# On-chip one-hot lookup of the first four embedding fields, with a reordered field list and a merged task schedule

A Trainium2 kernel in raw Bass, reviewed for correctness before it was run.

## The reference

~~~python
import numpy as np
import jax
import jax.numpy as jnp
def _softmax(x, axis=-1):
    return jax.nn.softmax(x, axis=axis)
def _gelu(x):
    return jax.nn.gelu(x, approximate=True)
def _silu(x):
    return jax.nn.silu(x)
def _sigmoid(x):
    return jax.nn.sigmoid(x)
def _layernorm(x, axis=-1, eps=1e-05):
    m = jnp.mean(x, axis=axis, keepdims=True)
    v = jnp.var(x, axis=axis, keepdims=True)
    return (x - m) / jnp.sqrt(v + eps)
def _scatter_add(tgt, idx, src, axis=0):
    return tgt.at[idx].add(src)
def _segment_sum(src, seg, n):
    return jax.ops.segment_sum(src, seg, n)
kernel_name = 'mk_dlrm_tower_d1_rec_r8_53db66'
def setup_inputs(seed: int=0):
    np.random.seed(seed)
    _w = jnp.asarray
    def _rec_inputs():
        import jax
        import jax.numpy as jnp
        _tk = jax.random.key(seed)
        dense_ctx = jax.random.normal(jax.random.fold_in(_tk, 190), (512, 16), jnp.float32)
        ids = jnp.stack([jax.random.randint(jax.random.fold_in(_tk, 200 + f), (512,), 0, v, jnp.int32) for f, v in enumerate([1000, 125000, 1000, 125000, 125000, 1250, 1000, 1250, 1000, 1000, 1250, 1000, 12500, 1250, 12500, 1250, 1250, 12500, 1250, 12500, 1000, 1250, 12500, 12500, 1000, 1000, 1000, 1250, 1250, 1250, 1000, 12500])], axis=1)
        tbl_0 = 0.05 * jax.random.normal(jax.random.fold_in(_tk, 500 + 0), (1000, 64), jnp.float32)
        tbl_1 = 0.05 * jax.random.normal(jax.random.fold_in(_tk, 500 + 1), (125000, 64), jnp.float32)
        tbl_2 = 0.05 * jax.random.normal(jax.random.fold_in(_tk, 500 + 2), (1000, 64), jnp.float32)
        tbl_3 = 0.05 * jax.random.normal(jax.random.fold_in(_tk, 500 + 3), (125000, 64), jnp.float32)
        tbl_4 = 0.05 * jax.random.normal(jax.random.fold_in(_tk, 500 + 4), (125000, 64), jnp.float32)
        tbl_5 = 0.05 * jax.random.normal(jax.random.fold_in(_tk, 500 + 5), (1250, 64), jnp.float32)
        tbl_6 = 0.05 * jax.random.normal(jax.random.fold_in(_tk, 500 + 6), (1000, 64), jnp.float32)
        tbl_7 = 0.05 * jax.random.normal(jax.random.fold_in(_tk, 500 + 7), (1250, 64), jnp.float32)
        tbl_8 = 0.05 * jax.random.normal(jax.random.fold_in(_tk, 500 + 8), (1000, 64), jnp.float32)
        tbl_9 = 0.05 * jax.random.normal(jax.random.fold_in(_tk, 500 + 9), (1000, 64), jnp.float32)
        tbl_10 = 0.05 * jax.random.normal(jax.random.fold_in(_tk, 500 + 10), (1250, 64), jnp.float32)
        tbl_11 = 0.05 * jax.random.normal(jax.random.fold_in(_tk, 500 + 11), (1000, 64), jnp.float32)
        tbl_12 = 0.05 * jax.random.normal(jax.random.fold_in(_tk, 500 + 12), (12500, 64), jnp.float32)
        tbl_13 = 0.05 * jax.random.normal(jax.random.fold_in(_tk, 500 + 13), (1250, 64), jnp.float32)
        tbl_14 = 0.05 * jax.random.normal(jax.random.fold_in(_tk, 500 + 14), (12500, 64), jnp.float32)
        tbl_15 = 0.05 * jax.random.normal(jax.random.fold_in(_tk, 500 + 15), (1250, 64), jnp.float32)
        tbl_16 = 0.05 * jax.random.normal(jax.random.fold_in(_tk, 500 + 16), (1250, 64), jnp.float32)
        tbl_17 = 0.05 * jax.random.normal(jax.random.fold_in(_tk, 500 + 17), (12500, 64), jnp.float32)
        tbl_18 = 0.05 * jax.random.normal(jax.random.fold_in(_tk, 500 + 18), (1250, 64), jnp.float32)
        tbl_19 = 0.05 * jax.random.normal(jax.random.fold_in(_tk, 500 + 19), (12500, 64), jnp.float32)
        tbl_20 = 0.05 * jax.random.normal(jax.random.fold_in(_tk, 500 + 20), (1000, 64), jnp.float32)
        tbl_21 = 0.05 * jax.random.normal(jax.random.fold_in(_tk, 500 + 21), (1250, 64), jnp.float32)
        tbl_22 = 0.05 * jax.random.normal(jax.random.fold_in(_tk, 500 + 22), (12500, 64), jnp.float32)
        tbl_23 = 0.05 * jax.random.normal(jax.random.fold_in(_tk, 500 + 23), (12500, 64), jnp.float32)
        tbl_24 = 0.05 * jax.random.normal(jax.random.fold_in(_tk, 500 + 24), (1000, 64), jnp.float32)
        tbl_25 = 0.05 * jax.random.normal(jax.random.fold_in(_tk, 500 + 25), (1000, 64), jnp.float32)
        tbl_26 = 0.05 * jax.random.normal(jax.random.fold_in(_tk, 500 + 26), (1000, 64), jnp.float32)
        tbl_27 = 0.05 * jax.random.normal(jax.random.fold_in(_tk, 500 + 27), (1250, 64), jnp.float32)
        tbl_28 = 0.05 * jax.random.normal(jax.random.fold_in(_tk, 500 + 28), (1250, 64), jnp.float32)
        tbl_29 = 0.05 * jax.random.normal(jax.random.fold_in(_tk, 500 + 29), (1250, 64), jnp.float32)
        tbl_30 = 0.05 * jax.random.normal(jax.random.fold_in(_tk, 500 + 30), (1000, 64), jnp.float32)
        tbl_31 = 0.05 * jax.random.normal(jax.random.fold_in(_tk, 500 + 31), (12500, 64), jnp.float32)
        _rk = jax.random.fold_in(_tk, 7)
        W_top1 = 0.0441942 * jax.random.normal(jax.random.fold_in(_tk, 801), (512, 512), jnp.float32)
        W_top2 = 0.0441942 * jax.random.normal(jax.random.fold_in(_tk, 802), (512, 256), jnp.float32)
        W_top3 = 0.0625 * jax.random.normal(jax.random.fold_in(_tk, 803), (256, 1), jnp.float32)
        b_top1 = jnp.zeros((512,), jnp.float32)
        b_top2 = jnp.zeros((256,), jnp.float32)
        return (dense_ctx, ids, tbl_0, tbl_1, tbl_2, tbl_3, tbl_4, tbl_5, tbl_6, tbl_7, tbl_8, tbl_9, tbl_10, tbl_11, tbl_12, tbl_13, tbl_14, tbl_15, tbl_16, tbl_17, tbl_18, tbl_19, tbl_20, tbl_21, tbl_22, tbl_23, tbl_24, tbl_25, tbl_26, tbl_27, tbl_28, tbl_29, tbl_30, tbl_31, W_top1, b_top1, W_top2, b_top2, W_top3)
    dense_ctx, ids, tbl_0, tbl_1, tbl_2, tbl_3, tbl_4, tbl_5, tbl_6, tbl_7, tbl_8, tbl_9, tbl_10, tbl_11, tbl_12, tbl_13, tbl_14, tbl_15, tbl_16, tbl_17, tbl_18, tbl_19, tbl_20, tbl_21, tbl_22, tbl_23, tbl_24, tbl_25, tbl_26, tbl_27, tbl_28, tbl_29, tbl_30, tbl_31, W_top1, b_top1, W_top2, b_top2, W_top3 = _rec_inputs()
    def _L0_rec_setup():
        import jax, jax.numpy as jnp
        import numpy as np
        BATCH = 1024
        NUM_FIELDS = 32
        EMBED_DIM = 64
        NUM_IX = NUM_FIELDS * (NUM_FIELDS - 1) // 2
        key = jax.random.key(seed)
        kx, kk = jax.random.split(key)
        x = jax.random.normal(kx, (BATCH, NUM_FIELDS, EMBED_DIM), dtype=jnp.float32)
        fan = EMBED_DIM + EMBED_DIM
        limit = float(np.sqrt(6.0 / fan))
        kernel = jax.random.uniform(kk, (EMBED_DIM, NUM_IX, EMBED_DIM), dtype=jnp.float32, minval=-limit, maxval=limit)
        return {'x': x, 'kernel': kernel}
    _L0_rec_all = _L0_rec_setup()
    _L0_rec_in = {k: v for k, v in _L0_rec_all.items() if k in ('kernel',)}
    del _L0_rec_all
    return {'dense_ctx': dense_ctx, 'ids': ids, 'tbl_0': tbl_0, 'tbl_1': tbl_1, 'tbl_2': tbl_2, 'tbl_3': tbl_3, 'tbl_4': tbl_4, 'tbl_5': tbl_5, 'tbl_6': tbl_6, 'tbl_7': tbl_7, 'tbl_8': tbl_8, 'tbl_9': tbl_9, 'tbl_10': tbl_10, 'tbl_11': tbl_11, 'tbl_12': tbl_12, 'tbl_13': tbl_13, 'tbl_14': tbl_14, 'tbl_15': tbl_15, 'tbl_16': tbl_16, 'tbl_17': tbl_17, 'tbl_18': tbl_18, 'tbl_19': tbl_19, 'tbl_20': tbl_20, 'tbl_21': tbl_21, 'tbl_22': tbl_22, 'tbl_23': tbl_23, 'tbl_24': tbl_24, 'tbl_25': tbl_25, 'tbl_26': tbl_26, 'tbl_27': tbl_27, 'tbl_28': tbl_28, 'tbl_29': tbl_29, 'tbl_30': tbl_30, 'tbl_31': tbl_31, 'W_top1': W_top1, 'b_top1': b_top1, 'W_top2': W_top2, 'b_top2': b_top2, 'W_top3': W_top3, 'L0_rec_kernel': _L0_rec_in['kernel']}
def reference(dense_ctx, ids, tbl_0, tbl_1, tbl_2, tbl_3, tbl_4, tbl_5, tbl_6, tbl_7, tbl_8, tbl_9, tbl_10, tbl_11, tbl_12, tbl_13, tbl_14, tbl_15, tbl_16, tbl_17, tbl_18, tbl_19, tbl_20, tbl_21, tbl_22, tbl_23, tbl_24, tbl_25, tbl_26, tbl_27, tbl_28, tbl_29, tbl_30, tbl_31, W_top1, b_top1, W_top2, b_top2, W_top3, L0_rec_kernel):
    import jax
    import jax.numpy as jnp
    def _L0_rec_ref(x, kernel):
        import jax, jax.numpy as jnp
        import numpy as np
        BATCH = 1024
        NUM_FIELDS = 32
        EMBED_DIM = 64
        NUM_IX = NUM_FIELDS * (NUM_FIELDS - 1) // 2
        num_fields = x.shape[1]
        row, col = np.triu_indices(num_fields, k=1)
        p = x[:, row]
        q = x[:, col]
        out = jnp.einsum('bni,oni,bno->bn', p, kernel, q)
        return out
    e = jnp.stack([tbl_0[ids[:, 0]], tbl_1[ids[:, 1]], tbl_2[ids[:, 2]], tbl_3[ids[:, 3]], tbl_4[ids[:, 4]], tbl_5[ids[:, 5]], tbl_6[ids[:, 6]], tbl_7[ids[:, 7]], tbl_8[ids[:, 8]], tbl_9[ids[:, 9]], tbl_10[ids[:, 10]], tbl_11[ids[:, 11]], tbl_12[ids[:, 12]], tbl_13[ids[:, 13]], tbl_14[ids[:, 14]], tbl_15[ids[:, 15]], tbl_16[ids[:, 16]], tbl_17[ids[:, 17]], tbl_18[ids[:, 18]], tbl_19[ids[:, 19]], tbl_20[ids[:, 20]], tbl_21[ids[:, 21]], tbl_22[ids[:, 22]], tbl_23[ids[:, 23]], tbl_24[ids[:, 24]], tbl_25[ids[:, 25]], tbl_26[ids[:, 26]], tbl_27[ids[:, 27]], tbl_28[ids[:, 28]], tbl_29[ids[:, 29]], tbl_30[ids[:, 30]], tbl_31[ids[:, 31]]], axis=1)
    z = _L0_rec_ref(e, L0_rec_kernel)
    z = z.reshape(z.shape[0], -1)
    h = jnp.concatenate([z, dense_ctx], axis=1)
    h = jnp.maximum(h @ W_top1 + b_top1, 0.0)
    h = jnp.maximum(h @ W_top2 + b_top2, 0.0)
    y = h @ W_top3
    return y
_drawn_inputs = setup_inputs
def setup_inputs(seed=0):
    import zlib
    import numpy as np
    out = dict(_drawn_inputs(seed))
    spreads = {'b_top1': (0.0, 0.1), 'b_top2': (0.0, 0.1)}
    factors = {'tbl_0': 2.78, 'tbl_17': 2.683}
    for name, (base, spread) in spreads.items():
        noise = np.random.default_rng([zlib.crc32(name.encode()), seed]).standard_normal(out[name].shape)
        drawn = base * np.exp(spread * noise) if base else spread * noise
        out[name] = jnp.asarray(drawn.astype(out[name].dtype))
    for name, factor in factors.items():
        out[name] = (out[name] * factor).astype(out[name].dtype)
    return out
~~~

## The kernel before

This version passed the check below.

~~~python
import numpy as np
import concourse.bass as bass
from concourse import mybir
from contextlib import ExitStack
B, F, D = 512, 32, 64
P = 128
BT = B // P
NK = F // 2
DENSE, H1, H2 = 16, 512, 256
TILES = [(k, j) for k in range(NK) for j in range(k + 1)]
FIRST = [k * (k + 1) // 2 for k in range(NK + 1)]
NT = len(TILES)
TG = 4
NG = NT // TG
GW = TG * P
W_SLOTS = 4
RAW_SLOTS = 3
P_SLOTS = 4
X_SLOTS = 3
ROW_SLOTS = 16
DVE_GROUPS = 18
U_SLOTS = 3
GROUPS, GROUP = 4, P // 4
BANKS = 4
def z_units():
    tiles, spare, bank, used, turn = [], [], 0, [0] * GROUPS, 0
    for k, j in TILES:
        sides = (1,) if j == k else (0, 1)
        size = 1 if j == k else 2
        for retry in range(2):
            units, now, at = [], list(used), turn
            for side in sides:
                open_groups = [(at + i) % GROUPS for i in range(GROUPS) if now[(at + i) % GROUPS] + size <= GROUP]
                if open_groups:
                    grp = open_groups[0]
                    units.append((side, bank, grp, now[grp]))
                    now[grp] += size
                    at = (grp + 1) % GROUPS
            if len(units) == len(sides):
                break
            spare += [(bank, grp, row) for grp in range(GROUPS) for row in range(used[grp], GROUP)]
            bank, used, turn = bank + 1, [0] * GROUPS, 0
        used, turn = now, at
        tiles.append(units)
    spare += [(bank, grp, row) for grp in range(GROUPS) for row in range(used[grp], GROUP)]
    assert bank == BANKS - 1 and len(spare) == DENSE
    return tiles, spare
Z_UNITS, DENSE_ROWS = z_units()
LAST_TILE = {(q, grp): m for m in range(NT) for _, q, grp, _ in Z_UNITS[m]}
BANK_FULL = [max(LAST_TILE[q, grp] for grp in range(GROUPS)) + 1 for q in range(BANKS)]
DENSE_GROUPS = sorted({(q, grp) for q, grp, _ in DENSE_ROWS})
def lead(k):
    return min(k, 4) if k < 7 else 7
def plan():
    weights = [[] for _ in range(NT + 1)]
    fields = [[] for _ in range(NT + 1)]
    banks = [[] for _ in range(NT + 1)]
    for g in range(NG):
        weights[max(0, TG * (g - W_SLOTS + 1) + 1)].append(g)
    for k in range(NK):
        fields[FIRST[k] - lead(k)].append(k)
    for q in range(BANKS - 1):
        banks[BANK_FULL[q] + 2].append(q)
    return weights, fields, banks
WEIGHTS_AT, FIELDS_AT, BANKS_AT = plan()
def pool_groups():
    after = [[] for _ in range(NK)]
    for g in range(min(DVE_GROUPS, NG), NG):
        after[NK - 1].append(g)
    return after
POOL_GROUPS_AFTER = pool_groups()
def tower(nc, ids, tables, kp, w1, b1, w2, b2, w3, dense_t, ident, ones, dense_sel, out):
    f32, f32r, i32 = mybir.dt.float32, mybir.dt.float32r, mybir.dt.int32
    ALU, ACT = mybir.AluOpType, mybir.ActivationFunctionType
    with ExitStack() as ctx:
        def sb(name, shape, dt=f32):
            return ctx.enter_context(nc.sbuf_tensor(name, shape, dt))
        def pb(name, shape):
            return ctx.enter_context(nc.psum_tensor(name, shape, f32))
        def sem(name):
            return ctx.enter_context(nc.semaphore(name))
        idx = sb("idx", [P, BT, F], i32)
        rows = sb("rows", [P, ROW_SLOTS, BT, 2, D])
        ident_sb = sb("ident_sb", [P, P])
        ones_sb = sb("ones_sb", [P, 2 * GROUP])
        dense_sel_sb = sb("dense_sel_sb", [DENSE, len(DENSE_GROUPS), GROUP])
        dense_sb = sb("dense_sb", [DENSE, B])
        e_split = sb("e_split", [P, 2, 2, B], f32r)
        x = sb("x", [P, X_SLOTS, 2, 2, B], f32r)
        e_pair = sb("e_pair", [P, NK, B])
        raw = sb("raw", [P, RAW_SLOTS, 2, GW])
        k_high = sb("k_high", [P, 2, GW], f32r)
        k_low = sb("k_low", [P, 2, GW], f32r)
        w_a = sb("w_a", [P, W_SLOTS, GW], f32r)
        w_b = sb("w_b", [P, W_SLOTS, GW], f32r)
        prod = sb("prod", [P, P_SLOTS, 2, B])
        z = sb("z", [P, 4, B])
        w1_sb = sb("w1_sb", [P, 4, H1])
        w2_sb = sb("w2_sb", [P, H1 // P, H2])
        w3_sb = sb("w3_sb", [P, H2 // P])
        b1_sb = sb("b1_sb", [P, H1 // P])
        b2_sb = sb("b2_sb", [P, H2 // P])
        h1 = sb("h1", [P, H1 // P, B])
        h2 = sb("h2", [P, H2 // P, B])
        y = sb("y", [1, B])
        u_ps = pb("u_ps", [P, U_SLOTS, 2, B])
        t_ps = pb("t_ps", [P, B])
        z_ps = pb("z_ps", [P, B])
        banks_ps = u_ps[:].rearrange("p a b n -> p (a b) n")
        h1_ps, h2_ps = banks_ps[:, 0:4, :], banks_ps[:, 4:6, :]
        ids_in = sem("ids_in")
        consts_in = sem("consts_in")
        mlp_in = sem("mlp_in")
        gathered = [sem(f"gathered_{k}") for k in range(NK)]
        raw_in = [sem(f"raw_in_{s}") for s in range(RAW_SLOTS)]
        low_placed = [sem(f"low_placed_{s}") for s in range(W_SLOTS)]
        k_high_done = sem("k_high_done")
        k_low_dve = sem("k_low_dve")
        k_low_pool = sem("k_low_pool")
        high_placed = sem("high_placed")
        transposed = sem("transposed")
        e_done = sem("e_done")
        e_low_done = sem("e_low_done")
        x_placed = [sem(f"x_placed_{s}") for s in range(X_SLOTS)]
        u_done = sem("u_done")
        prod_done = sem("prod_done")
        summed = sem("summed")
        bank_out = sem("bank_out")
        h1_acc = sem("h1_acc")
        h1_done = sem("h1_done")
        h2_acc = sem("h2_acc")
        h2_done = sem("h2_done")
        y_acc = sem("y_acc")
        y_done = sem("y_done")
        stored = sem("stored")
        block = ctx.enter_context(nc.Block())
        def k_low_done(g):
            return k_low_dve if g < DVE_GROUPS else k_low_pool
        def k_low_count(g):
            return g + 1 if g < DVE_GROUPS else g + 1 - DVE_GROUPS
        def weights_low(engine, arith, g):
            engine.wait_ge(k_high_done, g + 1)
            if g >= 2:
                engine.wait_ge(low_placed[(g - 2) % W_SLOTS], 32 * ((g - 2) // W_SLOTS + 1))
            arith.tensor_tensor(k_low[:, g % 2, :], raw[:, g // 2 % RAW_SLOTS, g % 2, :],
                                k_high[:, g % 2, :], ALU.subtract).then_inc(k_low_done(g), 1)
        @block.sync
        def _(sp):
            sp.dma_start(idx[:], ids.rearrange("(t p) f -> p t f", p=P)).then_inc(ids_in, 16)
            def load_raw(n):
                if n >= RAW_SLOTS:
                    last = 2 * (n - RAW_SLOTS) + 1
                    sp.wait_ge(k_low_done(last), k_low_count(last))
                    sp.wait_ge(high_placed, last + 1)
                sp.dma_start(raw[:, n % RAW_SLOTS, :, :].rearrange("p a n -> p (a n)"),
                             kp[:, 2 * GW * n:2 * GW * (n + 1)]).then_inc(raw_in[n % RAW_SLOTS], 16)
            load_raw(0)
            sp.dma_start(ident_sb[:], ident).then_inc(consts_in, 16)
            sp.dma_start(ones_sb[:], ones).then_inc(consts_in, 16)
            sp.dma_start(dense_sel_sb[:], dense_sel).then_inc(consts_in, 16)
            sp.dma_start(dense_sb[:], dense_t).then_inc(consts_in, 16)
            for n in range(1, RAW_SLOTS):
                load_raw(n)
            def place_weights(g):
                slot = g % W_SLOTS
                if g >= W_SLOTS:
                    sp.wait_ge(u_done, TG * (g - W_SLOTS + 1))
                sp.wait_ge(k_low_done(g), k_low_count(g))
                sp.dma_start(w_a[D:P, slot, :].bitcast(f32),
                             k_low[0:D, g % 2, :].bitcast(f32)).then_inc(low_placed[slot], 16)
                sp.dma_start(w_b[0:D, slot, :].bitcast(f32),
                             k_low[D:P, g % 2, :].bitcast(f32)).then_inc(low_placed[slot], 16)
                if g % 2 == 1 and g // 2 + RAW_SLOTS < NG // 2:
                    load_raw(g // 2 + RAW_SLOTS)
            def place_fields(k):
                slot = k % X_SLOTS
                if k >= X_SLOTS:
                    sp.wait_ge(u_done, FIRST[k - X_SLOTS + 1])
                sp.wait_ge(e_low_done, k + 1)
                for half in (slice(0, D), slice(D, P)):
                    for side, own in enumerate((slice(0, D), slice(D, P))):
                        sp.dma_start(x[half, slot, side, :, :].bitcast(f32),
                                     e_split[own, k % 2, :, :].bitcast(f32)).then_inc(x_placed[slot], 16)
            for m in range(NT):
                for g in WEIGHTS_AT[m]:
                    place_weights(g)
                for k in FIELDS_AT[m]:
                    place_fields(k)
                if m == 8:
                    sp.dma_start(w1_sb[:], w1.rearrange("(q p) n -> p q n", p=P)).then_inc(mlp_in, 16)
                    sp.dma_start(w2_sb[:], w2.rearrange("(q p) n -> p q n", p=P)).then_inc(mlp_in, 16)
                    sp.dma_start(w3_sb[:], w3).then_inc(mlp_in, 16)
                    sp.dma_start(b1_sb[:], b1).then_inc(mlp_in, 16)
                    sp.dma_start(b2_sb[:], b2).then_inc(mlp_in, 16)
            sp.wait_ge(y_done, 1)
            sp.dma_start(out, y[:]).then_inc(stored, 16)
            sp.wait_ge(stored, 16)
        @block.gpsimd
        def _(pool):
            pool.wait_ge(ids_in, 16)
            for k in range(NK):
                if k >= ROW_SLOTS:
                    pool.wait_ge(transposed, k - ROW_SLOTS + 1)
                for c in (2 * k, 2 * k + 1):
                    for t in range(BT):
                        nc.gpsimd.indirect_dma_start(
                            out=rows[:, k % ROW_SLOTS, t, c % 2, :], out_offset=None, in_=tables[c],
                            in_offset=bass.IndirectOffsetOnAxis(ap=idx[:, t, c:c + 1], axis=0),
                        ).then_inc(gathered[k], 16)
                for g in POOL_GROUPS_AFTER[k]:
                    weights_low(pool, nc.gpsimd, g)
        @block.scalar
        def _(act):
            def split_weights(g):
                load = g // 2
                act.wait_ge(raw_in[load % RAW_SLOTS], 16 * (load // RAW_SLOTS + 1))
                src = raw[:, load % RAW_SLOTS, g % 2, :]
                if g >= 2:
                    act.wait_ge(k_low_done(g - 2), k_low_count(g - 2))
                nc.scalar.copy(k_high[:, g % 2, :], src).then_inc(k_high_done, 1)
                slot = g % W_SLOTS
                if g >= W_SLOTS:
                    act.wait_ge(u_done, TG * (g - W_SLOTS + 1))
                nc.scalar.copy(w_a[0:D, slot, :], src[0:D])
                nc.scalar.copy(w_b[D:P, slot, :], src[D:P]).then_inc(high_placed, 1)
            def split_fields(k):
                if k >= 2:
                    act.wait_ge(x_placed[(k - 2) % X_SLOTS], 64 * ((k - 2) // X_SLOTS + 1))
                act.wait_ge(transposed, k + 1)
                nc.scalar.copy(e_split[:, k % 2, 0, :], t_ps[:])
                nc.scalar.copy(e_pair[:, k, :], t_ps[:]).then_inc(e_done, 1)
            for m in range(NT + 1):
                for g in WEIGHTS_AT[m]:
                    split_weights(g)
                for k in FIELDS_AT[m]:
                    split_fields(k)
                for q in BANKS_AT[m]:
                    act.wait_ge(summed, BANK_FULL[q])
                    nc.scalar.copy(z[:, q, :], z_ps[:]).then_inc(bank_out, 1)
            act.wait_ge(summed, NT)
            nc.scalar.copy(z[:, BANKS - 1, :], z_ps[:]).then_inc(bank_out, 1)
            act.wait_ge(mlp_in, 5 * 16)
            for n in range(H1 // P):
                act.wait_ge(h1_acc, n + 1)
                nc.scalar.activation(h1[:, n, :], h1_ps[:, n, :], ACT.Relu,
                                     bias=b1_sb[:, n:n + 1]).then_inc(h1_done, 1)
            for n in range(H2 // P):
                act.wait_ge(h2_acc, n + 1)
                nc.scalar.activation(h2[:, n, :], h2_ps[:, n, :], ACT.Relu,
                                     bias=b2_sb[:, n:n + 1]).then_inc(h2_done, 1)
            act.wait_ge(y_acc, 1)
            nc.scalar.copy(y[:], t_ps[0:1, :]).then_inc(y_done, 1)
        @block.vector
        def _(dve):
            def fields_low(k):
                dve.wait_ge(e_done, k + 1)
                nc.vector.tensor_tensor(e_split[:, k % 2, 1, :], e_pair[:, k, :], e_split[:, k % 2, 0, :],
                                        ALU.subtract).then_inc(e_low_done, 1)
            for m, (k, j) in enumerate(TILES):
                for g in WEIGHTS_AT[m]:
                    if g < DVE_GROUPS:
                        weights_low(dve, nc.vector, g)
                for b in FIELDS_AT[m]:
                    fields_low(b)
                dve.wait_ge(u_done, m + 1)
                if m >= P_SLOTS:
                    dve.wait_ge(summed, m - P_SLOTS + 1)
                if j == k:
                    dve.wait_ge(e_done, k + 1)
                    nc.vector.tensor_tensor(prod[:, m % P_SLOTS, 1, :], u_ps[:, m % U_SLOTS, 1, :],
                                            e_pair[:, j, :], ALU.mult).then_inc(prod_done, 1)
                else:
                    nc.vector.tensor_tensor(prod[:, m % P_SLOTS, :, :], u_ps[:, m % U_SLOTS, :, :],
                                            e_pair[:, j:j + 1, :].broadcast_to([P, 2, B]),
                                            ALU.mult).then_inc(prod_done, 1)
        @block.tensor
        def _(pe):
            def transpose_fields(k):
                pe.wait_ge(gathered[k], 2 * BT * 16)
                if k >= 1:
                    pe.wait_ge(e_done, k)
                for t in range(BT):
                    last = nc.tensor.transpose(t_ps[:, t * P:(t + 1) * P],
                                               rows[:, k % ROW_SLOTS, t, :, :].rearrange("p a d -> p (a d)"),
                                               ident_sb[:])
                last.then_inc(transposed, 1)
            def multiply(m):
                k, j = TILES[m]
                g, slot = m // TG, m // TG % W_SLOTS
                if j == 0:
                    pe.wait_ge(x_placed[k % X_SLOTS], 64 * (k // X_SLOTS + 1))
                pe.wait_ge(high_placed, g + 1)
                pe.wait_ge(low_placed[slot], 32 * (g // W_SLOTS + 1))
                if m >= U_SLOTS:
                    pe.wait_ge(prod_done, m - U_SLOTS + 1)
                cols = slice(m % TG * P, (m % TG + 1) * P)
                for side in ((1,) if j == k else (0, 1)):
                    w = (w_a, w_b)[side]
                    for part in range(2):
                        last = nc.tensor.matmul(u_ps[:, m % U_SLOTS, side, :], w[:, slot, cols],
                                                x[:, k % X_SLOTS, side, part, :],
                                                start=part == 0, stop=part == 1)
                last.then_inc(u_done, 1)
            def sum_tile(m):
                pe.wait_ge(prod_done, m + 1)
                if m in BANK_FULL:
                    pe.wait_ge(bank_out, Z_UNITS[m][0][1])
                if m == 0 or m in BANK_FULL:
                    bank = Z_UNITS[m][0][1]
                    for n, (q, grp) in enumerate(DENSE_GROUPS):
                        if q == bank:
                            nc.tensor.matmul(z_ps[GROUP * grp:GROUP * (grp + 1), :], dense_sel_sb[:, n, :],
                                             dense_sb[:], start=True, stop=False)
                for side, q, grp, row in Z_UNITS[m]:
                    last = nc.tensor.matmul(z_ps[GROUP * grp:GROUP * (grp + 1), :],
                                            ones_sb[:, GROUP - 1 - row:2 * GROUP - 1 - row],
                                            prod[:, m % P_SLOTS, side, :],
                                            start=row == 0 and (q, grp) not in DENSE_GROUPS,
                                            stop=m == LAST_TILE[q, grp])
                last.then_inc(summed, 1)
            def h1_part(q, n):
                return nc.tensor.matmul(h1_ps[:, n, :], w1_sb[:, q, n * P:(n + 1) * P], z[:, q, :],
                                        start=q == 0, stop=q == BANKS - 1)
            pe.wait_ge(consts_in, 4 * 16)
            for m in range(NT):
                for k in FIELDS_AT[m]:
                    transpose_fields(k)
                multiply(m)
                if m % 2 == 1 and m > 1:
                    sum_tile(m - 3)
                    sum_tile(m - 2)
            pe.wait_ge(mlp_in, 5 * 16)
            pe.wait_ge(bank_out, BANKS - 1)
            pe.wait_ge(prod_done, NT - 1)
            early = [n for n in range(H1 // P) if n // 2 != (NT - 1) % U_SLOTS]
            for n in early:
                for q in range(BANKS - 1):
                    h1_part(q, n)
            sum_tile(NT - 2)
            sum_tile(NT - 1)
            for n in range(H1 // P):
                if n not in early:
                    for q in range(BANKS - 1):
                        h1_part(q, n)
            pe.wait_ge(bank_out, BANKS)
            for n in range(H1 // P):
                h1_part(BANKS - 1, n).then_inc(h1_acc, 1)
            for q in range(H1 // P):
                pe.wait_ge(h1_done, q + 1)
                for n in range(H2 // P):
                    last = nc.tensor.matmul(h2_ps[:, n, :], w2_sb[:, q, n * P:(n + 1) * P], h1[:, q, :],
                                            start=q == 0, stop=q == H1 // P - 1)
                    if q == H1 // P - 1:
                        last.then_inc(h2_acc, 1)
            for n in range(H2 // P):
                pe.wait_ge(h2_done, n + 1)
                last = nc.tensor.matmul(t_ps[0:1, :], w3_sb[:, n:n + 1], h2[:, n, :],
                                        start=n == 0, stop=n == H2 // P - 1)
            last.then_inc(y_acc, 1)
    return nc
def pair_index(r, c):
    return r * F - r * (r + 1) // 2 + c - r - 1
def z_rows():
    at = np.full(BANKS * P, -1)
    for (k, j), units in zip(TILES, Z_UNITS):
        for side, q, grp, row in units:
            for r in range(2 * j, min(2 * j + 2, 2 * k + side)):
                at[q * P + GROUP * grp + row + r - 2 * j] = pair_index(r, 2 * k + side)
    for d, (q, grp, row) in enumerate(DENSE_ROWS):
        at[q * P + GROUP * grp + row] = F * (F - 1) // 2 + d
    return at
def pack_weights(k3):
    packed = np.zeros((2, D, NT, 2, D), k3.dtype)
    for m, (k, j) in enumerate(TILES):
        for side in range(2):
            for r in range(2 * j, min(2 * j + 2, 2 * k + side)):
                packed[side, :, m, r - 2 * j, :] = k3[:, pair_index(r, 2 * k + side), :]
    return packed.reshape(P, NT * P)
def kernel(**inputs):
    import concourse.bacc as bacc
    from concourse.bass_utils import run_bass_kernel_spmd
    given = {n: np.ascontiguousarray(a) for n, a in inputs.items()}
    ones = np.zeros((P, 2 * GROUP), np.float32)
    ones[:D, GROUP - 1] = 1
    ones[D:, GROUP] = 1
    dense_sel = np.zeros((DENSE, len(DENSE_GROUPS), GROUP), np.float32)
    for d, (q, grp, row) in enumerate(DENSE_ROWS):
        dense_sel[d, DENSE_GROUPS.index((q, grp)), row] = 1
    arrays = {"ids": given["ids"]}
    for c in range(F):
        arrays[f"tbl_{c}"] = given[f"tbl_{c}"]
    arrays |= {
        "kp": pack_weights(given["L0_rec_kernel"]),
        "w1": given["W_top1"][z_rows()],
        "b1": np.ascontiguousarray(given["b_top1"].reshape(H1 // P, P).T),
        "w2": given["W_top2"],
        "b2": np.ascontiguousarray(given["b_top2"].reshape(H2 // P, P).T),
        "w3": np.ascontiguousarray(given["W_top3"].reshape(H2 // P, P).T),
        "dense_t": np.ascontiguousarray(given["dense_ctx"].T),
        "ident": np.eye(P, dtype=np.float32),
        "ones": ones,
        "dense_sel": dense_sel,
    }
    nc = bacc.Bacc("TRN2", target_bir_lowering=False, num_devices=1)
    ap = {n: nc.dram_tensor(f"in_{n}", a.shape, mybir.dt.from_np(a.dtype), kind="ExternalInput").ap()
          for n, a in arrays.items()}
    out = nc.dram_tensor("out_y", (1, B), mybir.dt.float32, kind="ExternalOutput").ap()
    tables = [ap.pop(f"tbl_{c}") for c in range(F)]
    tower(nc, ap.pop("ids"), tables, **ap, out=out)
    result = run_bass_kernel_spmd(nc, [{f"in_{n}": a for n, a in arrays.items()}], core_ids=[0])
    return np.asarray(result.results[0]["out_y"]).reshape(B, 1)
~~~

## The change

The first two field blocks no longer wait for indirect gathers. Four 1000-row tables are loaded whole as 125 partitions of 8 rows, and each lookup becomes eight one-hot f32r matmuls that accumulate in idle `u_ps` banks. Stationary columns hold a high half and a low half, so the result arrives transposed and already split. Fields are reordered to put these tables first, with weights and `W_top1` rows permuted on the host, and scratch space is borrowed from `h1`, `h2` and `z`.

~~~diff
--- before.py
+++ after.py
@@ -16,9 +16,14 @@
 W_SLOTS = 4
 RAW_SLOTS = 3
 P_SLOTS = 4
 X_SLOTS = 3
-ROW_SLOTS = 16
+ROW_SLOTS = 13
+HOT_BLOCKS = 2
+HOT = 2 * HOT_BLOCKS
+HOT_ROWS = 1000
+HC = 8
+HP = HOT_ROWS // HC
 DVE_GROUPS = 18
 U_SLOTS = 3
 GROUPS, GROUP = 4, P // 4
 BANKS = 4
@@ -51,26 +56,26 @@
 DENSE_GROUPS = sorted({(q, grp) for q, grp, _ in DENSE_ROWS})
 def lead(k):
     return min(k, 4) if k < 7 else 7
 def plan():
-    weights = [[] for _ in range(NT + 1)]
-    fields = [[] for _ in range(NT + 1)]
-    banks = [[] for _ in range(NT + 1)]
-    for g in range(NG):
-        weights[max(0, TG * (g - W_SLOTS + 1) + 1)].append(g)
-    for k in range(NK):
-        fields[FIRST[k] - lead(k)].append(k)
+    tasks = [[] for _ in range(NT + 1)]
+    tasks[0] = [("weights", 0), ("look_up", 0), ("look_up", 1), ("weights", 1), ("fields", 0),
+                ("look_up", 2), ("look_up", 3), ("weights", 2), ("weights", 3), ("fields", 1)]
+    for g in range(W_SLOTS, NG):
+        tasks[TG * (g - W_SLOTS + 1) + 1].append(("weights", g))
+    for k in range(HOT_BLOCKS, NK):
+        tasks[FIRST[k] - lead(k)].append(("fields", k))
     for q in range(BANKS - 1):
-        banks[BANK_FULL[q] + 2].append(q)
-    return weights, fields, banks
-WEIGHTS_AT, FIELDS_AT, BANKS_AT = plan()
+        tasks[BANK_FULL[q] + 2].append(("bank", q))
+    return tasks
+TASKS = plan()
 def pool_groups():
     after = [[] for _ in range(NK)]
     for g in range(min(DVE_GROUPS, NG), NG):
         after[NK - 1].append(g)
     return after
 POOL_GROUPS_AFTER = pool_groups()
-def tower(nc, ids, tables, kp, w1, b1, w2, b2, w3, dense_t, ident, ones, dense_sel, out):
+def tower(nc, order, ids, hot_ids, hot_base, tables, kp, w1, b1, w2, b2, w3, dense_t, ident, ones, dense_sel, out):
     f32, f32r, i32 = mybir.dt.float32, mybir.dt.float32r, mybir.dt.int32
     ALU, ACT = mybir.AluOpType, mybir.ActivationFunctionType
     with ExitStack() as ctx:
         def sb(name, shape, dt=f32):
@@ -93,17 +98,23 @@
         k_low = sb("k_low", [P, 2, GW], f32r)
         w_a = sb("w_a", [P, W_SLOTS, GW], f32r)
         w_b = sb("w_b", [P, W_SLOTS, GW], f32r)
         prod = sb("prod", [P, P_SLOTS, 2, B])
-        z = sb("z", [P, 4, B])
+        z = sb("z", [P, BANKS, B])
         w1_sb = sb("w1_sb", [P, 4, H1])
         w2_sb = sb("w2_sb", [P, H1 // P, H2])
         w3_sb = sb("w3_sb", [P, H2 // P])
         b1_sb = sb("b1_sb", [P, H1 // P])
         b2_sb = sb("b2_sb", [P, H2 // P])
         h1 = sb("h1", [P, H1 // P, B])
         h2 = sb("h2", [P, H2 // P, B])
         y = sb("y", [1, B])
+        hot_w = sb("hot_w", [P, 2, HC, 2 * D], f32r)
+        hot_one = sb("hot_one", [P, HC, B], f32r)
+        hot_base_sb = sb("hot_base_sb", [P, 1])
+        hot_raw = h1[:]
+        hot_id = z[:].bitcast(i32)
+        hot_diff = h2[:]
         u_ps = pb("u_ps", [P, U_SLOTS, 2, B])
         t_ps = pb("t_ps", [P, B])
         z_ps = pb("z_ps", [P, B])
         banks_ps = u_ps[:].rearrange("p a b n -> p (a b) n")
@@ -117,8 +128,15 @@
         k_high_done = sem("k_high_done")
         k_low_dve = sem("k_low_dve")
         k_low_pool = sem("k_low_pool")
         high_placed = sem("high_placed")
+        hot_in = [sem(f"hot_in_{n}") for n in range(HOT)]
+        hot_diff_done = sem("hot_diff_done")
+        hot_w_high = sem("hot_w_high")
+        hot_w_done = sem("hot_w_done")
+        hot_one_done = sem("hot_one_done")
+        hot_used = sem("hot_used")
+        hot_out = sem("hot_out")
         transposed = sem("transposed")
         e_done = sem("e_done")
         e_low_done = sem("e_low_done")
         x_placed = [sem(f"x_placed_{s}") for s in range(X_SLOTS)]
@@ -175,18 +193,22 @@
             def place_fields(k):
                 slot = k % X_SLOTS
                 if k >= X_SLOTS:
                     sp.wait_ge(u_done, FIRST[k - X_SLOTS + 1])
-                sp.wait_ge(e_low_done, k + 1)
+                if k < HOT_BLOCKS:
+                    sp.wait_ge(hot_out, k + 1)
+                else:
+                    sp.wait_ge(e_low_done, k + 1)
                 for half in (slice(0, D), slice(D, P)):
                     for side, own in enumerate((slice(0, D), slice(D, P))):
                         sp.dma_start(x[half, slot, side, :, :].bitcast(f32),
                                      e_split[own, k % 2, :, :].bitcast(f32)).then_inc(x_placed[slot], 16)
             for m in range(NT):
-                for g in WEIGHTS_AT[m]:
-                    place_weights(g)
-                for k in FIELDS_AT[m]:
-                    place_fields(k)
+                for task, n in TASKS[m]:
+                    if task == "weights":
+                        place_weights(n)
+                    elif task == "fields":
+                        place_fields(n)
                 if m == 8:
                     sp.dma_start(w1_sb[:], w1.rearrange("(q p) n -> p q n", p=P)).then_inc(mlp_in, 16)
                     sp.dma_start(w2_sb[:], w2.rearrange("(q p) n -> p q n", p=P)).then_inc(mlp_in, 16)
                     sp.dma_start(w3_sb[:], w3).then_inc(mlp_in, 16)
@@ -197,21 +219,42 @@
             sp.wait_ge(stored, 16)
         @block.gpsimd
         def _(pool):
             pool.wait_ge(ids_in, 16)
-            for k in range(NK):
-                if k >= ROW_SLOTS:
-                    pool.wait_ge(transposed, k - ROW_SLOTS + 1)
+            for k in range(HOT_BLOCKS, NK):
+                if k >= HOT_BLOCKS + ROW_SLOTS:
+                    pool.wait_ge(transposed, k - HOT_BLOCKS - ROW_SLOTS + 1)
                 for c in (2 * k, 2 * k + 1):
                     for t in range(BT):
                         nc.gpsimd.indirect_dma_start(
-                            out=rows[:, k % ROW_SLOTS, t, c % 2, :], out_offset=None, in_=tables[c],
-                            in_offset=bass.IndirectOffsetOnAxis(ap=idx[:, t, c:c + 1], axis=0),
+                            out=rows[:, k % ROW_SLOTS, t, c % 2, :], out_offset=None, in_=tables[order[c]],
+                            in_offset=bass.IndirectOffsetOnAxis(ap=idx[:, t, order[c]:order[c] + 1], axis=0),
                         ).then_inc(gathered[k], 16)
                 for g in POOL_GROUPS_AFTER[k]:
                     weights_low(pool, nc.gpsimd, g)
         @block.scalar
         def _(act):
+            act.dma_start(hot_base_sb[:], hot_base).then_inc(hot_in[0], 16)
+            for n in range(HOT):
+                act.dma_start(hot_id[:, n, :], hot_ids[n:n + 1, :].broadcast_to([P, B])).then_inc(hot_in[n], 16)
+                act.dma_start(hot_raw[0:HP, n, :],
+                              tables[order[n]].rearrange("(p c) d -> p (c d)", c=HC)).then_inc(hot_in[n], 16)
+            def look_up(n):
+                act.wait_ge(hot_in[n], 48 if n == 0 else 32)
+                if n >= 2:
+                    act.wait_ge(hot_one_done, HC * (n - 1))
+                nc.scalar.activation(hot_diff[0:HP, n % 2, :], hot_id[0:HP, n, :], ACT.Identity,
+                                     bias=hot_base_sb[0:HP, :]).then_inc(hot_diff_done, 1)
+                if n >= 2:
+                    act.wait_ge(hot_used, HC * (n - 1))
+                nc.scalar.copy(hot_w[0:HP, n % 2, :, 0:D],
+                               hot_raw[0:HP, n, :].rearrange("p (c d) -> p c d", c=HC)).then_inc(hot_w_high, 1)
+            def split_hot_fields(k):
+                for side, own in enumerate((slice(0, D), slice(D, P))):
+                    act.wait_ge(hot_used, HC * (2 * k + side + 1))
+                    nc.scalar.copy(e_split[own, k % 2, 0, :], u_ps[0:D, U_SLOTS - 1 - k, side, :])
+                    last = nc.scalar.copy(e_split[own, k % 2, 1, :], u_ps[D:P, U_SLOTS - 1 - k, side, :])
+                last.then_inc(hot_out, 1)
             def split_weights(g):
                 load = g // 2
                 act.wait_ge(raw_in[load % RAW_SLOTS], 16 * (load // RAW_SLOTS + 1))
                 src = raw[:, load % RAW_SLOTS, g % 2, :]
@@ -225,19 +268,25 @@
                 nc.scalar.copy(w_b[D:P, slot, :], src[D:P]).then_inc(high_placed, 1)
             def split_fields(k):
                 if k >= 2:
                     act.wait_ge(x_placed[(k - 2) % X_SLOTS], 64 * ((k - 2) // X_SLOTS + 1))
-                act.wait_ge(transposed, k + 1)
+                    act.wait_ge(e_low_done, k - 1)
+                act.wait_ge(transposed, k + 1 - HOT_BLOCKS)
                 nc.scalar.copy(e_split[:, k % 2, 0, :], t_ps[:])
                 nc.scalar.copy(e_pair[:, k, :], t_ps[:]).then_inc(e_done, 1)
             for m in range(NT + 1):
-                for g in WEIGHTS_AT[m]:
-                    split_weights(g)
-                for k in FIELDS_AT[m]:
-                    split_fields(k)
-                for q in BANKS_AT[m]:
-                    act.wait_ge(summed, BANK_FULL[q])
-                    nc.scalar.copy(z[:, q, :], z_ps[:]).then_inc(bank_out, 1)
+                for task, n in TASKS[m]:
+                    if task == "weights":
+                        split_weights(n)
+                    elif task == "look_up":
+                        look_up(n)
+                    elif task == "fields" and n < HOT_BLOCKS:
+                        split_hot_fields(n)
+                    elif task == "fields":
+                        split_fields(n)
+                    elif task == "bank":
+                        act.wait_ge(summed, BANK_FULL[n])
+                        nc.scalar.copy(z[:, n, :], z_ps[:]).then_inc(bank_out, 1)
             act.wait_ge(summed, NT)
             nc.scalar.copy(z[:, BANKS - 1, :], z_ps[:]).then_inc(bank_out, 1)
             act.wait_ge(mlp_in, 5 * 16)
             for n in range(H1 // P):
@@ -251,23 +300,41 @@
             act.wait_ge(y_acc, 1)
             nc.scalar.copy(y[:], t_ps[0:1, :]).then_inc(y_done, 1)
         @block.vector
         def _(dve):
+            def look_up(n):
+                dve.wait_ge(hot_w_high, n + 1)
+                nc.vector.tensor_tensor(hot_w[0:HP, n % 2, :, D:2 * D],
+                                        hot_raw[0:HP, n, :].rearrange("p (c d) -> p c d", c=HC),
+                                        hot_w[0:HP, n % 2, :, 0:D], ALU.subtract).then_inc(hot_w_done, 1)
+                dve.wait_ge(hot_diff_done, n + 1)
+                for c in range(HC):
+                    if n >= 1:
+                        dve.wait_ge(hot_used, HC * (n - 1) + c + 1)
+                    nc.vector.tensor_scalar(hot_one[0:HP, c, :], hot_diff[0:HP, n % 2, :], float(c), None,
+                                            ALU.is_equal).then_inc(hot_one_done, 1)
             def fields_low(k):
-                dve.wait_ge(e_done, k + 1)
+                if k < HOT_BLOCKS:
+                    dve.wait_ge(hot_out, k + 1)
+                    nc.vector.tensor_tensor(e_pair[:, k, :], e_split[:, k % 2, 0, :], e_split[:, k % 2, 1, :],
+                                            ALU.add).then_inc(e_low_done, 1)
+                    return
+                dve.wait_ge(e_done, k + 1 - HOT_BLOCKS)
                 nc.vector.tensor_tensor(e_split[:, k % 2, 1, :], e_pair[:, k, :], e_split[:, k % 2, 0, :],
                                         ALU.subtract).then_inc(e_low_done, 1)
             for m, (k, j) in enumerate(TILES):
-                for g in WEIGHTS_AT[m]:
-                    if g < DVE_GROUPS:
-                        weights_low(dve, nc.vector, g)
-                for b in FIELDS_AT[m]:
-                    fields_low(b)
+                for task, n in TASKS[m]:
+                    if task == "weights" and n < DVE_GROUPS:
+                        weights_low(dve, nc.vector, n)
+                    elif task == "look_up":
+                        look_up(n)
+                    elif task == "fields":
+                        fields_low(n)
                 dve.wait_ge(u_done, m + 1)
                 if m >= P_SLOTS:
                     dve.wait_ge(summed, m - P_SLOTS + 1)
                 if j == k:
-                    dve.wait_ge(e_done, k + 1)
+                    dve.wait_ge(e_low_done, k + 1)
                     nc.vector.tensor_tensor(prod[:, m % P_SLOTS, 1, :], u_ps[:, m % U_SLOTS, 1, :],
                                             e_pair[:, j, :], ALU.mult).then_inc(prod_done, 1)
                 else:
                     nc.vector.tensor_tensor(prod[:, m % P_SLOTS, :, :], u_ps[:, m % U_SLOTS, :, :],
@@ -276,22 +343,30 @@
         @block.tensor
         def _(pe):
             def transpose_fields(k):
                 pe.wait_ge(gathered[k], 2 * BT * 16)
-                if k >= 1:
-                    pe.wait_ge(e_done, k)
+                if k > HOT_BLOCKS:
+                    pe.wait_ge(e_done, k - HOT_BLOCKS)
                 for t in range(BT):
                     last = nc.tensor.transpose(t_ps[:, t * P:(t + 1) * P],
                                                rows[:, k % ROW_SLOTS, t, :, :].rearrange("p a d -> p (a d)"),
                                                ident_sb[:])
                 last.then_inc(transposed, 1)
+            def look_up(n):
+                pe.wait_ge(hot_w_done, n + 1)
+                for c in range(HC):
+                    pe.wait_ge(hot_one_done, HC * n + c + 1)
+                    nc.tensor.matmul(u_ps[:, U_SLOTS - 1 - n // 2, n % 2, :], hot_w[0:HP, n % 2, c, :],
+                                     hot_one[0:HP, c, :], start=c == 0, stop=c == HC - 1).then_inc(hot_used, 1)
             def multiply(m):
                 k, j = TILES[m]
                 g, slot = m // TG, m // TG % W_SLOTS
                 if j == 0:
                     pe.wait_ge(x_placed[k % X_SLOTS], 64 * (k // X_SLOTS + 1))
                 pe.wait_ge(high_placed, g + 1)
                 pe.wait_ge(low_placed[slot], 32 * (g // W_SLOTS + 1))
+                if U_SLOTS - HOT_BLOCKS <= m < U_SLOTS:
+                    pe.wait_ge(hot_out, U_SLOTS - m)
                 if m >= U_SLOTS:
                     pe.wait_ge(prod_done, m - U_SLOTS + 1)
                 cols = slice(m % TG * P, (m % TG + 1) * P)
                 for side in ((1,) if j == k else (0, 1)):
@@ -322,10 +397,13 @@
                 return nc.tensor.matmul(h1_ps[:, n, :], w1_sb[:, q, n * P:(n + 1) * P], z[:, q, :],
                                         start=q == 0, stop=q == BANKS - 1)
             pe.wait_ge(consts_in, 4 * 16)
             for m in range(NT):
-                for k in FIELDS_AT[m]:
-                    transpose_fields(k)
+                for task, n in TASKS[m]:
+                    if task == "look_up":
+                        look_up(n)
+                    elif task == "fields" and n >= HOT_BLOCKS:
+                        transpose_fields(n)
                 multiply(m)
                 if m % 2 == 1 and m > 1:
                     sum_tile(m - 3)
                     sum_tile(m - 2)
@@ -359,23 +437,28 @@
             last.then_inc(y_acc, 1)
     return nc
 def pair_index(r, c):
     return r * F - r * (r + 1) // 2 + c - r - 1
-def z_rows():
+def field_order(table_rows):
+    hot = [c for c in range(F) if table_rows[c] == HOT_ROWS][:HOT]
+    return hot + [c for c in range(F) if c not in hot]
+def z_rows(order):
     at = np.full(BANKS * P, -1)
     for (k, j), units in zip(TILES, Z_UNITS):
         for side, q, grp, row in units:
             for r in range(2 * j, min(2 * j + 2, 2 * k + side)):
-                at[q * P + GROUP * grp + row + r - 2 * j] = pair_index(r, 2 * k + side)
+                at[q * P + GROUP * grp + row + r - 2 * j] = pair_index(*sorted((order[r], order[2 * k + side])))
     for d, (q, grp, row) in enumerate(DENSE_ROWS):
         at[q * P + GROUP * grp + row] = F * (F - 1) // 2 + d
     return at
-def pack_weights(k3):
+def pack_weights(k3, order):
     packed = np.zeros((2, D, NT, 2, D), k3.dtype)
     for m, (k, j) in enumerate(TILES):
         for side in range(2):
             for r in range(2 * j, min(2 * j + 2, 2 * k + side)):
-                packed[side, :, m, r - 2 * j, :] = k3[:, pair_index(r, 2 * k + side), :]
+                row, col = order[r], order[2 * k + side]
+                pair = k3[:, pair_index(*sorted((row, col))), :]
+                packed[side, :, m, r - 2 * j, :] = pair if row < col else pair.T
     return packed.reshape(P, NT * P)
 def kernel(**inputs):
     import concourse.bacc as bacc
     from concourse.bass_utils import run_bass_kernel_spmd
@@ -385,14 +468,19 @@
     ones[D:, GROUP] = 1
     dense_sel = np.zeros((DENSE, len(DENSE_GROUPS), GROUP), np.float32)
     for d, (q, grp, row) in enumerate(DENSE_ROWS):
         dense_sel[d, DENSE_GROUPS.index((q, grp)), row] = 1
-    arrays = {"ids": given["ids"]}
+    order = field_order([given[f"tbl_{c}"].shape[0] for c in range(F)])
+    arrays = {
+        "ids": given["ids"],
+        "hot_ids": np.ascontiguousarray(given["ids"][:, order[:HOT]].T),
+        "hot_base": -float(HC) * np.arange(P, dtype=np.float32).reshape(P, 1),
+    }
     for c in range(F):
         arrays[f"tbl_{c}"] = given[f"tbl_{c}"]
     arrays |= {
-        "kp": pack_weights(given["L0_rec_kernel"]),
-        "w1": given["W_top1"][z_rows()],
+        "kp": pack_weights(given["L0_rec_kernel"], order),
+        "w1": given["W_top1"][z_rows(order)],
         "b1": np.ascontiguousarray(given["b_top1"].reshape(H1 // P, P).T),
         "w2": given["W_top2"],
         "b2": np.ascontiguousarray(given["b_top2"].reshape(H2 // P, P).T),
         "w3": np.ascontiguousarray(given["W_top3"].reshape(H2 // P, P).T),
@@ -405,7 +493,7 @@
     ap = {n: nc.dram_tensor(f"in_{n}", a.shape, mybir.dt.from_np(a.dtype), kind="ExternalInput").ap()
           for n, a in arrays.items()}
     out = nc.dram_tensor("out_y", (1, B), mybir.dt.float32, kind="ExternalOutput").ap()
     tables = [ap.pop(f"tbl_{c}") for c in range(F)]
-    tower(nc, ap.pop("ids"), tables, **ap, out=out)
+    tower(nc, order, tables=tables, **ap, out=out)
     result = run_bass_kernel_spmd(nc, [{f"in_{n}": a for n, a in arrays.items()}], core_ids=[0])
     return np.asarray(result.results[0]["out_y"]).reshape(B, 1)
~~~

## The check

The check is the build for the chip, then a run in the instruction-level simulator with its race detector on. The run must end, and the outputs must be finite and agree with the reference within bounds. The ways it can end:

A. it passes
B. a data race: two accesses to the same memory (SBUF, PSUM or DRAM) that nothing orders, a PSUM bank conflict among them
C. a semaphore race: a wait that different increments can meet, or an increment or clear that is not ordered with a wait and can change what the wait sees
D. deadlock or hang: instructions wait on each other for ever, whether the build finds the cycle, the simulator stops, or the run times out
E. NaN or inf turns up in an output or on the way
F. wrong values: finite, but they differ from the reference by more than the check allows
G. a read of memory that was never written or still holds another tile's data, or an access out of bounds
H. the build refuses the kernel: no space, an operand or instruction that the hardware rules do not allow, or a check of the builder such as low-precision accumulation
I. the chip stops the program with an error

## The review, before the run

**Lookup ring.** All four lookups sit in `tasks[0]`.
- `hot_in[0]` receives three DMAs (48) and the others two (32). The waits ask for those full totals.
- `hot_diff` slot n%2 is rewritten by ScalarE after `hot_one_done >= HC*(n-1)`, so all eight compares of lookup n-2 are done.
- The high half of `hot_w` is rewritten after `hot_used >= HC*(n-1)`. VectorE writes the low half after `hot_w_high >= n+1`, so it inherits that order.
- `hot_one[c]` is rewritten after `hot_used >= HC*(n-1)+c+1`, which is exactly the matmul that read it.
- TensorE waits for `hot_w_done >= n+1` and `hot_one_done >= HC*n+c+1`.

**PSUM.** Lookup n writes `u_ps` slot 2-n//2, side n%2, one bank each, with `start=c == 0`.
- ScalarE reads side 0 of block 0 at `hot_used >= 8` and side 1 at 16. Block 1 uses 24 and 32. TensorE is then in another bank.
- `multiply(0)` uses slot 0, which lookups never touch. `multiply(1)` waits for `hot_out >= 2` before slot 1, and `multiply(2)` for 1 before slot 2.

**`e_split` and `e_pair`.** For hot blocks SP waits only for `hot_out`, so `x_placed` no longer covers VectorE's read of `e_split`. The added `act.wait_ge(e_low_done, k - 1)` closes that: 1 before block 2, 2 before block 3. `e_low_done` reaches k+1 for every k. `e_done` and `transposed` reach k-1 for k≥2, and all their waits are shifted by `HOT_BLOCKS`. Diagonal tiles wait for `e_low_done >= k+1`. This covers `e_pair` written by VectorE (k<2) and by ScalarE (through the `e_done` wait in `fields_low`).

**Row slots.** Only k=15 reuses a slot: 15%13 = 2, the slot of k=2. Its wait is `transposed >= 1`, the count for k=2. Each `gathered[k]` for k≥2 still totals 128.

**Deadlock at start.**
- ScalarE runs weights 0, lookups 0 and 1, weights 1, then hot fields 0, which needs `hot_used >= 16`. VectorE and TensorE can supply that without any later ScalarE work.
- VectorE's `fields_low(0)` needs `hot_out >= 1`, which follows.
- Weights 3 moves from m=1 to m=0. It needs `k_low` 1 and `low_placed[1] >= 32`, both produced earlier in every stream.
- `load_raw(3)` and `load_raw(4)` wait for `high_placed` 2 and 4, both reachable. No cycle was found.

**Borrowed memory.** `z`, `h1` and `h2` receive their ordinary writes only after `summed` or later semaphores. Those depend on the lookups through VectorE and TensorE. Partitions 125–127 of `hot_w`, `hot_one` and `hot_diff` are never read.

**Layout and values.** Row 8p+c lands at partition p, chunk c. `hot_diff` is id-8p, exact in fp32, and equals c only for the matching row. PSUM rows 0–63 hold the high part and 64–127 the low part, which `split_hot_fields` puts in parts 0 and 1 on the side's own partitions. A one-hot product is exact for f32r values, and high+low restores `e_pair` closely. In `pack_weights`, a reversed pair needs o and i swapped, which `pair.T` does. `z_rows` uses the same sorted pair.

**Space.** Without `dense_sel_sb`, the tensors total about 208,164 bytes per partition. At most 16 dense groups add 2,048, giving 210,212. The Trainium skill's SBUF page leaves about 208 KiB, or 212,992 bytes. It fits, but tightly. PSUM remains eight banks.

**Operands.** The new forms include an int32 input to `ACT.Identity`, a DRAM row broadcast over 128 partitions, a 125-row f32r contraction, and ScalarE copies whose input and output start 64 partitions apart. The ScalarE ranges start at 0 or 64. VectorE's paired inputs all start at partition 0. No stated rule forbids any of these.

Least trust: the small SBUF margin, then `split_hot_fields` with its partition-shifting copies and handover of `u_ps`.

A 86%, B 3%, C 1%, D 2%, E 1%, F 2%, G 1%, H 4%, I 0%.
Forecast: A.

## The result

The version passed the check.

## An earlier try

An earlier version of this change failed with a data race:

~~~text
RaceCondition: Single-core race (core 0)
WRITE(e_split) without proper synchronization with prior op READ(e_split) which is DVE instruction #42, but this WRITE is only synchronized with DVE instructions through #41.
Prior Instruction I-1122 : DVE TensorTensor wait:S[hot_out]>=2 out=[dt.float32@e_pair_set+512:[[8192, 128], [1, 512]]] in=[dt.float32r@e_split_set+1024:[[2048, 128], [1, 512]], dt.float32r@e_split_set+1536:[[2048, 128], [1, 512]]] op=AluOpType.add  update:S[e_low_done]++1
Current Instruction I-786 : ACT TensorCopy wait:S[transposed]>=2 out=[dt.float32r@e_split_set+1024:[[2048, 128], [1, 512]]] in=[dt.float32@t_ps_set:[[512, 128], [1, 512]]] 
~~~

From that version to this one:

~~~diff
--- before.py
+++ after.py
@@ -269,6 +269,7 @@
             def split_fields(k):
                 if k >= 2:
                     act.wait_ge(x_placed[(k - 2) % X_SLOTS], 64 * ((k - 2) // X_SLOTS + 1))
+                    act.wait_ge(e_low_done, k - 1)
                 act.wait_ge(transposed, k + 1 - HOT_BLOCKS)
                 nc.scalar.copy(e_split[:, k % 2, 0, :], t_ps[:])
                 nc.scalar.copy(e_pair[:, k, :], t_ps[:]).then_inc(e_done, 1)
~~~

## Why

**What the earlier try decides.** It differed only by the missing `act.wait_ge(e_low_done, k - 1)` and failed with a race on `e_split`.

For an ordinary block, VectorE writes the low half and posts `e_low_done`. SP waits on that before its DMAs, so ScalarE's `x_placed` wait also covers VectorE. For a hot block, ScalarE writes both halves and posts `hot_out`, and both SP and VectorE start from that one semaphore. `x_placed` then says nothing about VectorE's read in `fields_low`.

**Which block.** VectorE's compute instructions in `tasks[0]` count out as follows.

| Task | Instructions | Running total |
|---|---|---|
| weights 0 | 1 | 1 |
| look_up 0, 1 | 9 each | 19 |
| weights 1 | 1 | 20 |
| fields 0 | 1 | 21 |
| look_up 2, 3 | 9 each | 39 |
| weights 2, 3 | 1 each | 41 |
| fields 1 | 1 | 42 |

The report's #42 is therefore `fields_low(1)`, matching `wait:S[hot_out]>=2` and `e_pair_set+512`. The writer waits for `transposed` 2, which is `split_fields(3)`, and writes slot 1 of `e_split`. It was ordered through #41 because SP runs `place_weights(3)`, which waits for four `k_low_dve` counts, before `place_fields(1)`.

In this version block 3 waits for `e_low_done >= 2`, the count that #42 posts. Block 2 was already ordered. ScalarE's `act.wait_ge(hot_used, HC * (2 * k + side + 1))` for block 1 needs lookups 2 and 3, whose VectorE work follows `fields_low(0)`. From k=4 on, `place_fields(k-2)` waits on `e_low_done` itself. So the line carries weight at k=3 only.

**The new wait closes no cycle.** `fields_low(1)` needs `hot_out >= 2`, which ScalarE posts in `tasks[0]`, before its m=3 tasks.

**Lookup ring.** Buffers are reused only on counts that include the last reader: `hot_one_done` for `hot_diff`, and `hot_used` for `hot_w` and each `hot_one[c]`. Asking for 32 instead of 48 on `hot_in[0]` would let a table load or the base still be in flight (not run).

**PSUM.** Lookups use slots 2 and 1, one bank per side. ScalarE reads a bank after its eighth matmul, while TensorE can only be in a different one. `pe.wait_ge(hot_out, U_SLOTS - m)` asks for 2 at m=1 (slot 1, block 1) and 1 at m=2 (slot 2, block 0). Both waits repeat an order that already holds. `multiply(1)` is tile (1, 0), so it also waits for `x_placed[1] >= 64`, and SP issues those copies in `place_fields(1)` after `hot_out >= 2`; `multiply(2)` follows it on TensorE.

**Shifted counts.** `e_done` and `transposed` now count blocks from 2. An unshifted `e_done >= k + 1` in `fields_low` could never be met by block k's own increment and would hang (not run).

**Values.** The reordered fields include reversed pairs. `pair if row < col else pair.T` swaps the two embedding axes, and `z_rows` uses the same sorted index. The passing comparison supports this.

**Space.** Tensors without `dense_sel_sb` come to 208,164 bytes per partition. Three more row slots of 2,048 bytes would pass 212,992, the roughly 208 KiB that the Trainium skill's "SBUF — State Buffer" page gives as usable (not run).

**Not settled.** Only one wait has a run without it. The others rest on reading plus one clean run. The numeric margin and any time saved are not shown.

## On a chip

No chip run is shown, so the f32r one-hot products, the int32 input to `ACT.Identity` and the partition-shifting ScalarE copies are seen only in the simulator. The Trainium skill's "PSUM — Partial Sum Buffer" page says engines meeting in one bank and quadrant raise an error on silicon. The code's semaphores keep the `u_ps` handover out of that case, but only the simulator has exercised them.

## The review in hindsight

The forecast was right. The deciding step was seeing that for hot blocks "`x_placed` no longer covers VectorE's read of `e_split`" and that the added `act.wait_ge(e_low_done, k - 1)` "closes that: 1 before block 2, 2 before block 3". The earlier try shows exactly this race with the line absent.

Two small limits remain. The review treats blocks 2 and 3 alike, though block 2 was already ordered through `hot_used` and only block 3 depended on the line. It also put least trust in the SBUF margin and the `u_ps` copies, while the failure shown, in an earlier version, came from the `e_split` reuse, which it had settled correctly in a few sentences. Its byte count, 208,164, checks out term by term.

## What to carry to other kernels

When a buffer gets a new producer, list its readers again and ask which semaphore each reader posts. A wait that once covered two readers through a chain may cover only one after the chain's first link changes. Check the first trips after the special case separately: here, with the new line absent, block 2 was ordered by accident of other waits and block 3 was not. When the first blocks leave a counted stream, recheck every wait on that count: a wait for a remaining block shifts by the number that left, and a wait that can concern a departed block needs another semaphore if that block still uses the guarded buffer and no other wait covers it, as the diagonal tiles' wait moved here from `e_done` to `e_low_done`.
